# A change to a kernel

A Trainium2 kernel in raw Bass. Each change is traced through the code before it is run; then its result is given, and at the end why.

## The inputs

From the reference program:

~~~python
kernel_name = 'mk_adaln_ffn_d2_seqx_r4_cb9d26'
~~~

The reference program's inputs, by name, type and shape:

~~~text
x: float32 [4, 512, 256]
cond_8: float32 [4, 8]
L0_cond_weight: float32 [8, 256, 256]
L0_cond_mask: float32 [256, 256]
L0_cond_bias: float32 [256]
L0_ffn_router_w: float32 [8, 256]
L0_ffn_expert_weights: float32 [8, 256, 256]
L1_cond_W_base: float32 [256, 256]
L1_cond_b_base: float32 [256]
L1_cond_As: float32 [8, 16, 256]
L1_cond_Bs: float32 [8, 256, 16]
L1_ffn_gate_w: float32 [256, 8]
L1_ffn_exp_gate: float32 [8, 256, 352]
L1_ffn_exp_up: float32 [8, 256, 352]
L1_ffn_exp_down: float32 [8, 352, 256]
L1_ffn_sh_gate: float32 [2, 256, 352]
L1_ffn_sh_up: float32 [2, 256, 352]
L1_ffn_sh_down: float32 [2, 352, 256]
~~~

## The kernel

This version passes the check below. Parts that the changes do not touch are left out, as marked.

~~~python
from contextlib import ExitStack
import concourse.bass as bass
from concourse import mybir
ALU = mybir.AluOpType
ACT = mybir.ActivationFunctionType
AX = mybir.AxisListType
F32 = mybir.dt.float32
F16 = mybir.dt.float16
I32 = mybir.dt.int32
P = 128
HI, LO = 0, 1
PASSES = ((HI, HI), (LO, HI), (HI, LO))
# ... lines 13 to 22 left out
def build_program(nc, cond_gt, cond_er, xT, x, wc, mask, bias0, router, w0, wbase, bias1, lora_a, lora_b,
                  gate, w1, out):
    _, KT, N = xT.shape
    D = KT * P
    B = cond_er.shape[1]
    GH, _, TQ = wc.shape[1:4]
    Q = P // TQ
    E = gate.shape[2]
    S = N // B
    NT = N // P
    TPB = S // P
# ... lines 34 to 38 left out
    FS = [min(P, F - P * f) for f in range(FT)]
    SHARED = NEXP - E
    FLAT = NEXP * WE
    NP = NT
    PIECE = FLAT // NP
    SHARES = 8
    K_TOP = 2
    TILES = (N * K_TOP + E * (P - 1)) // P
    PAD = E // 2
    LOOPS = (TILES - 5) // 2
    TWO = NT // 2
    SF = SHARED * F
    REST = SF % P
    ST = SF // P + 1
    SR = [P] * (ST - 1) + [REST]
    DOWN_PASSES = [((HI, HI), (LO, HI), (HI, LO))] * (ST - 1) + [((HI, HI), (HI, LO))]
    EARLY = 3 * ST + 3
    DOWN = {EARLY + 1: 2}
    WARM = 8
    SCALED = {EARLY + 1: (0, 1), B * ST - 1: (2, 3)}
    ROW = 2 * D
    DUMMY = 2 * P
    ENTRIES = K_TOP * NT
    ND = B // 2
    NTD = ND * TPB
    NTR = NT - NTD
    TWO_D = NTD // 2
    DENSE = slice(0, NTD)
    SORTED = slice(NTD, NT)
    TILES0 = (NTR * P * K_TOP + E * (P - 1)) // P
    BURST = 4
# ... lines 70 to 82 stand in the diff
    slot_rows = nc.dram_tensor("slot_rows", (TILES0 * P, ROW), F16).ap()
    slot_out = nc.dram_tensor("slot_out", (TILES0 * P, D), F32).ap()
    with ExitStack() as ctx:
        def sb(name, shape, dt, where=ctx):
            return where.enter_context(nc.sbuf_tensor(name, shape, dt))
        def sem(name):
            return ctx.enter_context(nc.semaphore(name))
        def flat(ap):
            return ap.rearrange("p a b -> p (a b)")
        xrow = sb("xrow", [P, NT, ROW], F16)
        hs = sb("hs", [P, 2, KT, N], F16)
        x1 = sb("x1", [P, NT, D], F32)
        w1s = sb("w1s", [P, 2, FLAT], F16)
        wls = sb("wls", [P, B, 2, KT, D], F16)
# ... lines 97 to 103 left out
        ident16 = sb("ident16", [P, P], F16)
        before = sb("before", [P, P], F16)
# ... lines 106 to 120 left out
        t1 = sb("t1", [P, NT, E], F32)
        t2 = sb("t2", [P, NT, E], F32)
        lg = sb("lg", [P, NT, E], F32)
        ex = sb("ex", [P, NT, E], F32)
        oh1 = sb("oh1", [P, NT, E], F32)
        oh2 = sb("oh2", [P, NT, E], F32)
        coef = sb("coef", [P, NT, E], F32)
        sel16 = sb("sel16", [P, 2 * NT, E], F16)
        st = sb("st", [P, 9, NT], F32)
        M1, K1, M2, SUM, S2, REC, BIAS, W1, W2 = (st[:, i, :] for i in range(9))
        cnt = sb("cnt", [P, E], I32)
        scan = sb("scan", [P, 2, PAD + E], F32)
        base = sb("base", [P, E], F32)
        idx = sb("idx", [P, 2, NT], I32)
        tef = sb("tef", [1, TILES], F32)
        te = sb("te", [1, TILES], I32)
# ... lines 137 to 143 stand in the diff
        xs = xrow[:].rearrange("p t (a k n) -> p t a k n", a=2, k=KT)
        l0 = ExitStack()
        w0_raw = sb("w0_raw", [P, PAIRS, KT, PW], F32, l0)
        first = ExitStack()
        mask_in = sb("mask_in", [P, KT * D], F32, first)
        stack = sb("stack", [P, Q], F32, first)
        mix = sb("mix", [P, GH * B, Q], F32, first)
        warm = sb("warm", [P, 512], F16, first)
        wacc = sb("wacc", [P, B, KT * D], F32, first)
        first.close()
        second = ExitStack()
        piece = sb("piece", [P, 2, PIECE], F32, second)
        la = sb("la", [P, D], F32, second)
        lb = sb("lb", [P, D], F32, second)
# ... lines 158 to 160 left out
        zrow = sb("zrow", [P, ROW], F16, second)
        second.close()
        l0.close()
        sil = sb("sil", [P, 2, S], F32)
        prod = sb("prod", [P, 2, S], F32)
        yg0 = sb("yg0", [P, K_TOP, TPB, D], F32)
        rows = sb("rows", [P, 2, ROW], F16)
        rT = sb("rT", [P, 2, 2, KT, P], F16)
        ract = sb("ract", [P, 2, 2, F], F16)
        aT = sb("aT", [P, 2, FT, 2, P], F16)
        yb = sb("yb", [P, 2, D], F32)
        acts = sb("acts", [P, 2, ST, 2, S], F16)
        hot_lo = yg0[:].rearrange("p k t d -> p (k t d)").bitcast(F16).rearrange("p (n m) -> p n m", n=ENTRIES)
        hot_hi = wls[:].rearrange("p b a k d -> p (b a k d)")[:, 0:ENTRIES * 2 * TILES].rearrange(
            "p (n a i) -> p n a i", n=ENTRIES, a=2)
        wc_in = x1[:].rearrange("p a b -> p (a b)").rearrange("p (h k q w) -> p h k q w", h=GH, k=KT, q=TQ)
        w0_in = [w0_raw[:, j] for j in range(PAIRS)]
# ... lines 178 to 187 stand in the diff
        bank = [ctx.enter_context(nc.psum_tensor(f"bank{i}", [P, 512], F32)) for i in range(8)]
        bank16 = [b[:].bitcast(F16) for b in bank]
        rank0 = bank[4][:, D:D + NTR * E + E]
        rank1 = bank[6][:, D:D + NT * E + E]
        slot_sums = bank[7][:, D + NT * E:D + NT * E + 2 * TILES]
        names = (
            "s_y",
            "s_mask",
            "s_small",
            "s_lw",
            "s_tok",
            "s_const",
            "s_pool",
# ... lines 201 to 222 left out
            "s_rt0",
            "s_rows0",
# ... lines 225 to 230 left out
            "s_cmb0",
# ... lines 232 to 279 left out
        sm = {n: sem(n) for n in names}
# ... lines 281 to 284 left out
        s_piece = [sem(f"s_piece{c}") for c in range(NP)]
        s_row = [sem(f"s_row{c}") for c in range(2)]
        s_load0 = [sem(f"s_load0{c}") for c in range(DEEP)]
        s_kept0 = [sem(f"s_kept0{c}") for c in range(DEEP)]
        s_top = [sem(f"s_top{c}") for c in range(NTR)]
# ... lines 290 to 292 left out
        PARTS = [slice(0, TPB), slice(TPB, NT)]
        ALL = slice(0, NT)
        block = ctx.enter_context(nc.Block())
        def w_gu(hl, k, g, f):
            full = SF - REST
            o = k * 2 * SF + (g * full + f * P if f < ST - 1 else 2 * full)
            return w1s[:, hl, o:o + (P if f < ST - 1 else 2 * REST)]
        def w_dn(hl, f):
            o = KT * 2 * SF + f * D
            return w1s[:, hl, o:o + D]
# ... lines 303 to 310 left out
        def gate_logits(layer, tiles):
            o = tiles.start * E + (D if layer and tiles.start >= NTD else 0)
            return bank[6 + layer][:, o:o + (tiles.stop - tiles.start) * E]
        def burst(i):
            u = i - BURST_AT
            return range(u * BURST, min((u + 1) * BURST, TILES0)) if 0 <= u < BURSTS else ()
        def turned_rows(i):
            u = burst(i)
            return [t for t in ((*range(2),) if i == BURST_AT else ()) + tuple(s + 2 for s in u) if t < TILES0]
# ... lines 320 to 335 left out
        def _(sp):
            sp.dma_start(ycol[:], cond_gt).then_inc(sm["s_y"], 16)
            for k in range(KT):
                for h in range(GH):
                    sp.dma_start(wc_in[:, h, k], wc[:, h, k]).then_inc(s_wc[h * KT + k], 16)
            sp.dma_start(mask_in[:], mask).then_inc(sm["s_mask"], 16)
            def load_x(c):
                sp.dma_start(x_in[c], xT[:, :, c * S:(c + 1) * S]).then_inc(s_xin[c], 16)
            def load_w0(j):
                sp.dma_start(w0_in[j], w0[:, :, j * PW:(j + 1) * PW]).then_inc(s_w0in[j], 16)
# ... lines 346 to 351 left out
            sp.wait_ge(sm["s_mixed"], B)
            sp.dma_start(x1[:, 0:TPB], x[:, 0:TPB]).then_inc(s_x1[0], 16)
            load_w0(2)
            load_w0(3)
            sp.dma_start(x1[:, TPB:NT], x[:, TPB:NT]).then_inc(s_x1[1], 16)
            sp.wait_ge(sm["s_h"], B * KT)
            sp.wait_ge(sm["s_const"], 1)
            sp.dma_start(la[:], lora_a).then_inc(sm["s_lw"], 16)
            sp.dma_start(lb[:], lora_b).then_inc(sm["s_lw"], 16)
            sp.dma_start(wb_in[:], wbase).then_inc(sm["s_lw"], 16)
            def keep(c):
                sp.wait_ge(sm["s_rows"], (c + 1) * TPB)
                sp.dma_start(token_store[c * S:(c + 1) * S, :].rearrange("(t p) w -> p t w", p=P),
                             xrow[:, c * TPB:(c + 1) * TPB]).then_inc(sm["s_tok"], 16)
# ... lines 366 to 373 stand in the diff
                sp.dma_start(rows0[i % DEEP], slot_rows[i * P:(i + 1) * P, :]).then_inc(s_load0[i % DEEP], 16)
            def keep_out0(i):
                sp.wait_ge(sm["s_y0"], i + 1)
                sp.dma_start(slot_out[i * P:(i + 1) * P, :], yb0[i % DEEP]).then_inc(s_kept0[i % DEEP], 16)
# ... lines 378 to 384 stand in the diff
                if n == 2:
                    clear(TILES0 // 2, TILES0)
            keep(0)
# ... lines 388 to 406 stand in the diff
            for c in range(B):
                for k in range(K_TOP):
                    at = DUMMY + k * N + c * S
                    sp.dma_start(yg[c][:, k], results[at:at + S, :].rearrange("(t p) d -> p t d", p=P)
                                 ).then_inc(s_yg[c], 16)
            for t in range(0, NT, 2):
                sp.wait_ge(sm["s_acc"], t + 2)
                sp.wait_ge(sm["s_cmb"], t + 2)
                sp.dma_start(out[:, t:t + 2], x1[:, t:t + 2]).then_inc(sm["s_out"], 16)
            sp.wait_ge(sm["s_out"], 16 * TWO)
        @block.gpsimd
        def _(pool):
            done = [0]
# ... lines 420 to 433 left out
                           allow_small_or_imprecise_dtypes=True)
            nc.gpsimd.iota(dummy[:, TILES - 1:TILES], [[0, 1]], base=(TILES - 1) % 2 * P, channel_multiplier=1,
                           allow_small_or_imprecise_dtypes=True)
            nc.gpsimd.iota(rank_e[:], [[-1, E]], base=E, channel_multiplier=0, allow_small_or_imprecise_dtypes=True)
            nc.gpsimd.iota(tile_no[:], [[1, TILES], [0, E]], base=0, channel_multiplier=0,
                           allow_small_or_imprecise_dtypes=True)
            nc.gpsimd.memset(scan[:], 0.0)
            nc.gpsimd.memset(sel16[:], 0.0)
            nc.gpsimd.memset(zrow[:], 0.0)
            link(nc.gpsimd.memset(ones16[:], 1.0))
            nc.gpsimd.affine_select(out=ident16[:], in_=ones16[:], compare_op=ALU.is_equal, fill=0.0, base=0,
                                    pattern=[[-1, P]], channel_multiplier=1)
            nc.gpsimd.affine_select(out=before[:], in_=ones16[:], compare_op=ALU.is_gt, fill=0.0, base=0,
# ... lines 447 to 453 stand in the diff
                if share == SHARES - 1:
                    ins.then_inc(sm["s_pclo"], 1)
            def low_parts(n):
# ... lines 457 to 468 stand in the diff
                low_parts(n)
            pool.wait_ge(sm["s_slots0"], 1)
            pool.wait_ge(sm["s_zero"], 16 * 2)
            for t in range(NTR):
                for k in range(K_TOP):
# ... lines 474 to 489 stand in the diff
            pool.wait_ge(sm["s_rowid"], 1)
            def fetch(i):
                if i >= 2:
                    pool.wait_ge(sm["s_ra"], i - 1)
                pool.indirect_dma_start(rows[:, i % 2], None, token_store,
                                        bass.IndirectOffsetOnAxis(row_in[:, i:i + 1], 0)).then_inc(s_row[i % 2], 16)
            def put(i):
                pool.wait_ge(sm["s_ry"], i + 1)
                pool.indirect_dma_start(results, bass.IndirectOffsetOnAxis(row_out[:, i:i + 1], 0),
                                        yb[:, i % 2], None).then_inc(s_put[i % 2], 16)
            for s in range(-4, TILES + 1):
                if known(s + 4):
                    fetch(s + 4)
                if known(s - 1):
                    put(s - 1)
            for t in range(NT):
# ... lines 506 to 509 left out
                nc.gpsimd.tensor_tensor(x1[:, t], x1[:, t], yg[c][:, 0, q], ALU.add).then_inc(sm["s_add1"], 1)
        @block.scalar
        def _(act):
            def h_hi(layer, c):
                act.wait_ge(sm["s_bsc"], 1)
                for o in range(KT):
                    i = layer * B * KT + c * KT + o
                    act.wait_ge(sm["s_h"], i + 1)
                    nc.scalar.activation(hs[:, HI, o, c * S:(c + 1) * S], h_bank(i)[:], ACT.Identity,
                                         bias=b_sc[:, layer, o:o + 1]).then_inc(sm["s_hhi"], 1)
            def w0_hi(j):
                act.wait_ge(s_w0in[j], 16)
                nc.scalar.activation(w0s[:, HI, :, j * PW:(j + 1) * PW], w0_in[j], ACT.Copy,
# ... lines 523 to 532 left out
            nc.scalar.activation(rs[:, :, HI], rin[:], ACT.Copy, scale=SW).then_inc(sm["s_rsp"], 1)
# ... lines 534 to 541 left out
            w0_hi(1)
            h_hi(0, 3)
            w0_hi(2)
            w0_hi(3)
            act.wait_ge(s_x1[0], 16)
            def add_bias(t):
                nc.scalar.activation(x1[:, t], x1[:, t], ACT.Identity, bias=BIAS[:, t:t + 1]).then_inc(sm["s_bias"], 1)
            def tr_hi(m):
                act.wait_ge(sm["s_tr"], m + 1)
                nc.scalar.activation(xs[:, 2 * m:2 * m + 2, HI], turned(m), ACT.Copy, scale=SX).then_inc(sm["s_trhi"], 1)
            def copy_rows(c, tiles=(0, TPB - 1)):
                for t in range(c * TPB + tiles[0], c * TPB + tiles[1] + 1):
                    act.wait_ge(sm["s_rt"], t + 1)
                    nc.scalar.activation(xrow[:, t], bank16[4 + t % 2][:, 0:2 * D],
# ... lines 556 to 566 stand in the diff
                nc.scalar.activation(piece[:, n % 2], piece[:, n % 2], ACT.Copy, scale=SW).then_inc(sm["s_pcsc"], 1)
# ... lines 568 to 578 stand in the diff
                    act.wait_ge(s_kept0[i % DEEP], 16 * (i // DEEP))
                nc.scalar.activation(yb0[i % DEEP], bank[6 + i % 2][:, D:2 * D], ACT.Copy).then_inc(sm["s_y0"], 1)
            def wl_hi(b):
                act.wait_ge(sm["s_wlf"], b + 1)
                nc.scalar.activation(flat(wls[:, b, HI]), wl[:, b % 2], ACT.Copy).then_inc(sm["s_wlhi"], 1)
            for m in range(TWO_D):
                if m == 1:
                    exps(1, PARTS[1], 1.0 / (SH0 * SW))
                if m == 3:
                    h_hi(1, 0)
                split_piece(2 * m)
                if m >= 1:
                    tr_hi(m - 1)
                wl_hi(m)
                if m == 0:
                    act.wait_ge(sm["s_comb"], 2 * E)
                    act.wait_ge(sm["s_r0"], 1)
# ... lines 596 to 612 stand in the diff
            def shared_act(i):
                c, f, p = i // ST, i % ST, side(i)
                M = SR[f]
                gate = bank[2 * p][0:P] if f < ST - 1 else bank[2 * p][REST:2 * REST]
                if i == 0:
                    tr_hi(TWO_D - 1)
                act.wait_ge(sm["s_gu"], i + 1)
                if i >= 2:
                    act.wait_ge(sm["s_prod"], i - 1)
                nc.scalar.activation(sil[0:M, p], gate, ACT.Silu, scale=1.0 / (SH1 * SW)).then_inc(sm["s_sil"], 1)
                if i == 1:
                    h_hi(1, 1)
                if i == 8:
                    copy_rows(1, (0, 1))
                if i == 9:
                    copy_rows(1, (2, 3))
                for t in burst(i)[:1]:
                    out0(t)
                act.wait_ge(sm["s_prod"], i + 1)
                if f == 0 and c >= 2:
                    act.wait_ge(sm["s_dn"], (c - 1) * TPB)
                nc.scalar.activation(acts[0:M, c % 2, f, HI], prod[0:M, p], ACT.Copy).then_inc(sm["s_ahi"], 1)
                for t in burst(i)[1:]:
# ... lines 636 to 666 stand in the diff
                i, q = s + 1, 1 - par
                if known(i):
                    act.wait_ge(sm["s_rg"], i + 1)
                    if again(i):
                        act.wait_ge(sm["s_rprod"], i - 1)
                    nc.scalar.activation(sil[:, q, 0:F], bank[2 * q][:, 0:F], ACT.Silu,
                                         scale=1.0 / (SH1 * SW)).then_inc(sm["s_rsil"], 1)
                    act.wait_ge(sm["s_rprod"], i + 1)
                    if again(i):
                        act.wait_ge(sm["s_rc"], i - 1)
                    nc.scalar.activation(ract[:, q, HI], prod[:, q, 0:F], ACT.Copy).then_inc(sm["s_rhi"], 1)
                i = s - 1
                if known(i):
# ... lines 680 to 682 left out
                    nc.scalar.activation(yb[:, q], bank[6 + q][:, 0:D], ACT.Copy).then_inc(sm["s_ry"], 1)
# ... lines 684 to 686 left out
            for i in range(EARLY, B * ST):
                shared_act(i)
                for c in SCALED.get(i, ()):
                    act.wait_ge(s_yg[c], 16 * K_TOP)
                    act.wait_ge(sm["s_w1"], 1)
                    for t in range(c * TPB, (c + 1) * TPB):
                        y = yg[c][:, 0, t % TPB]
                        nc.scalar.activation(y, y, ACT.Copy, scale=W1[:, t:t + 1]).then_inc(sm["s_scaled"], 1)
        @block.vector
        def _(dve):
# ... lines 697 to 701 left out
            def h_lo(layer, c):
                for o in range(KT):
                    i = layer * B * KT + c * KT + o
                    dve.wait_ge(sm["s_hhi"], i + 1)
                    nc.vector.scalar_tensor_tensor(hs[:, LO, o, c * S:(c + 1) * S], h_bank(i)[:],
                                                   b_sc[:, layer, o:o + 1], hs[:, HI, o, c * S:(c + 1) * S],
# ... lines 708 to 712 left out
            def w0_lo(j):
                dve.wait_ge(sm["s_w0hi"], j + 1)
                cols = slice(j * PW, (j + 1) * PW)
                nc.vector.scalar_tensor_tensor(w0s[:, LO, :, cols], w0_in[j], SW, w0s[:, HI, :, cols],
# ... lines 717 to 731 left out
            nc.vector.scalar_tensor_tensor(rs[:, :, LO].rearrange("p a k e -> p a (k e)"),
                                           rin[:].rearrange("p a k e -> p a (k e)"), SW,
                                           rs[:, :, HI].rearrange("p a k e -> p a (k e)"),
# ... lines 735 to 740 left out
            def per_expert(a):
                return a.unsqueeze(1).to_broadcast([P, NT, E])
# ... lines 743 to 758 left out
            def selected(tiles, s):
                n = NT + (tiles.start if s == "s_sel" else 0)
                nc.vector.tensor_copy(sel16[:, n:n + tiles.stop - tiles.start], t1[:, tiles]).then_inc(sm[s], 1)
            def shares0(part, tiles):
                dve.wait_ge(sm["s_exp"], part + 1)
# ... lines 764 to 776 left out
            def take_logits(layer, part, tiles):
                dve.wait_ge(sm["s_log"], 4 + part if layer else 2 * part + 1)
                at = gate_logits(layer, tiles).rearrange("p (t e) -> p t e", e=E)
                ins = nc.vector.tensor_copy(lg[:, tiles], at)
                ins.then_inc(sm["s_lg"], 1)
                dve.wait_ge(sm["s_lg"], 2 * layer + part + 1)
# ... lines 783 to 791 left out
            def tr_lo(m):
                dve.wait_ge(sm["s_trhi"], m + 1)
                nc.vector.scalar_tensor_tensor(xs[:, 2 * m:2 * m + 2, LO], turned(m), SX, xs[:, 2 * m:2 * m + 2, HI],
# ... lines 795 to 806 left out
            def wl_lo(b):
                dve.wait_ge(sm["s_wlhi"], b + 1)
                nc.vector.tensor_tensor(flat(wls[:, b, LO]), wl[:, b % 2], flat(wls[:, b, HI]),
# ... lines 810 to 840 left out
            def slots0():
                slot_numbers(rank0[:, 0:NTR * E], SORTED)
# ... lines 843 to 848 left out
            def tile_experts0():
                over = prod[0:1, 0, 0:TILES0 * E].rearrange("p (t e) -> p t e", e=E)
                link(nc.vector.tensor_tensor(over, tile_no[:, 0:TILES0],
                                             scan[0:1, 1, PAD:].unsqueeze(1).to_broadcast([1, TILES0, E]), ALU.is_ge))
                link(nc.vector.tensor_reduce(tef[:, 0:TILES0], over, AX.X, ALU.add))
                nc.vector.tensor_scalar(te0[:], tef[:, 0:TILES0], float(E - 1), float(D), ALU.min,
                                        ALU.mult).then_inc(sm["s_idx0"], 1)
            def operand0(i):
                dve.wait_ge(sm["s_t0"], i + 1)
                if i >= 2:
                    dve.wait_ge(sm["s_m0"], i - 1)
                nc.vector.tensor_copy(rT0[:, i % 2].rearrange("p a k n -> p (a k n)").bitcast(F32),
                                      bank[4 + i % 2][:, D:2 * D]).then_inc(sm["s_x0"], 1)
            def combine0(t):
                for k in range(K_TOP):
                    for a in range(2):
                        r = t - NTD + a
                        if k == 0:
                            dve.wait_ge(s_top[r], 16 * K_TOP)
# ... lines 868 to 874 stand in the diff
                slot_numbers(rank1[:, 0:NT * E], ALL)
                link(nc.vector.tensor_copy(idx[:], st[:, 7:9]))
                link(nc.vector.tensor_scalar(idx[:], idx[:], 7, None, ALU.arith_shift_right))
                link(nc.vector.tensor_copy(slot_hi[:], idx[:].rearrange("p k t -> p (k t)")))
                nc.vector.scalar_tensor_tensor(slot_lo[:], slot_hi[:], -float(P),
                                               st[:, 7:9].rearrange("p k t -> p (k t)"),
                                               ALU.mult, ALU.add).then_inc(sm["s_slots"], 1)
                dve.wait_ge(sm["s_slots"], 1)
            def hot_lanes(k):
                for n in range(k * ENTRIES // TPB, (k + 1) * ENTRIES // TPB):
                    nc.vector.tensor_scalar(hot_lo[:, n], lane16[:], slot_lo[:, n:n + 1], None, ALU.is_equal)
            def hot_tiles(step):
                shape = [P, ENTRIES, TILES]
# ... lines 888 to 896 left out
            def slot_tokens():
# ... lines 898 to 904 left out
                link(nc.vector.tensor_scalar(aux_f[:], inv[:, 1], NT + 1.5, -float(N), ALU.is_gt, ALU.mult))
# ... lines 906 to 917 left out
            def combine(t):
                c, q = t // TPB, t % TPB
                dve.wait_ge(sm["s_add1"], t + 1)
                nc.vector.scalar_tensor_tensor(x1[:, t], yg[c][:, 1, q], W2[:, t:t + 1], x1[:, t],
                                               ALU.mult, ALU.add).then_inc(sm["s_cmb"], 1)
            def shared_dve(i):
# ... lines 924 to 941 left out
                low = acts[:, c % 2, f, LO] if f < ST - 1 else acts[REST:2 * REST, c % 2, f, HI]
                nc.vector.tensor_tensor(low, prod[0:M, p], acts[0:M, c % 2, f, HI],
# ... lines 944 to 946 left out
            def accumulate(c, tiles=(), quarters=range(TPB)):
                if c == B - 1:
                    dve.wait_ge(sm["s_cmb"], NT)
                for q in quarters:
                    t = c * TPB + q
                    dve.wait_ge(sm["s_dn"], t + 1)
                    nc.vector.scalar_tensor_tensor(x1[:, t], bank[4 + q][:, 0:D], 1.0 / (SA * SW), x1[:, t],
# ... lines 954 to 958 left out
            for m in range(TWO_D):
# ... lines 960 to 963 left out
                for j in range(PAIRS):
                    n = 2 * (m * PAIRS + j)
                    for h in range(2):
                        e = 2 * j + h
                        for a in range(2):
# ... lines 969 to 973 left out
                            nc.vector.scalar_tensor_tensor(x1[:, t], bank[(n + a) % 4][:, h * D:(h + 1) * D],
                                                           coef[:, t, e:e + 1], x1[:, t], ALU.mult,
# ... lines 976 to 983 left out
                    if m == 2 and j == 0:
                        dve.wait_ge(sm["s_rank0"], 1)
                        groups(rank0[:, NTR * E:])
# ... lines 987 to 1005 left out
            for i in range(EARLY):
                shared_dve(i)
                if i == 9:
                    dve.wait_ge(sm["s_m0"], TILES0)
# ... lines 1010 to 1033 left out
                if i == 14:
                    dve.wait_ge(sm["s_rank"], 1)
                    groups(rank1[:, NT * E:])
# ... lines 1037 to 1047 left out
            def step(s, par):
# ... lines 1049 to 1066 left out
                if known(i):
# ... lines 1068 to 1072 left out
                    nc.vector.tensor_tensor(ract[:, q, LO], prod[:, q, 0:F], ract[:, q, HI],
# ... lines 1074 to 1078 left out
            for i in range(EARLY, B * ST):
# ... lines 1080 to 1083 left out
                elif TPB <= t < 2 * TPB:
# ... lines 1085 to 1087 left out
            for t in range(t, NT):
# ... lines 1089 to 1091 left out
        def _(pe):
            def group(out_ap, terms, s=None):
                for i, (l, r) in enumerate(terms):
                    mm = nc.tensor.matmul(out_ap, l, r, start=(i == 0), stop=(i == len(terms) - 1))
                if s is not None:
                    mm.then_inc(sm[s], 1)
                return mm
# ... lines 1099 to 1102 left out
            for k in range(KT):
                for h in range(GH):
                    pe.wait_ge(s_wc[h * KT + k], 16)
                    for b in range(B):
                        for q in range(TQ):
                            mm = nc.tensor.matmul(bank[b][q * Q:(q + 1) * Q, k * D:(k + 1) * D], mix[:, h * B + b],
                                                  wc_in[:, h, k, q], start=(h == 0), stop=(h == GH - 1))
                        if h == GH - 1 and k == KT - 1:
                            mm.then_inc(sm["s_mixed"], 1)
# ... lines 1112 to 1125 left out
            def logits(layer, c):
                pe.wait_ge(sm["s_hlo"], (layer * B + c + 1) * KT)
                for t in range(c * TPB, (c + 1) * TPB):
                    mm = group(gate_logits(layer, slice(t, t + 1)),
                               [(hs[:, a, k, t * P:(t + 1) * P], rs[:, layer, b, k, :])
                                for k in range(KT) for a, b in PASSES])
                if c % 2 == 1 or (layer == 0 and c == 0):
                    mm.then_inc(sm["s_log"], 1)
# ... lines 1134 to 1141 left out
            def lora(b):
# ... lines 1143 to 1145 left out
                for k in range(KT):
                    mm = nc.tensor.matmul(bank[7][:, k * D:(k + 1) * D], la[:, k * P:(k + 1) * P], lbw[:, b % 2],
                                          start=True, stop=True)
                mm.then_inc(sm["s_lora"], 1)
            def transposes(m):
                if m < TWO_D:
                    pe.wait_ge(sm["s_comb"], (m + 1) * 2 * E)
                else:
                    pe.wait_ge(sm["s_cmb0"], (m - TWO_D + 1) * 2 * K_TOP)
                    pe.wait_ge(sm["s_prod"], ND * ST - 1 + (m - TWO_D) // 2)
                if m == 0:
                    pe.wait_ge(sm["s_bias"], 2)
                    pe.wait_ge(sm["s_lg"], 2)
                elif m < TWO_D:
                    pe.wait_ge(sm["s_trlo"], m)
                for a in range(2):
# ... lines 1162 to 1178 stand in the diff
                nc.tensor.matmul(out_ap[:, 0:n * E], before[:], sel[:, NT * E:(NT + n) * E], start=True, stop=False)
                for d in range(1, n):
                    nc.tensor.matmul(out_ap[:, 0:n * E], ones16[:], sel[:, (NT - d) * E:(NT + n - d) * E],
                                     start=False, stop=(d == n - 1))
                for t in range(NT, NT + n):
                    mm = nc.tensor.matmul(out_ap[:, n * E:n * E + E], ones16[:], sel[:, t * E:(t + 1) * E],
                                          start=(t == NT), stop=(t == NT + n - 1))
                mm.then_inc(sm[s], 1)
            def token_rows(c, tiles):
                for t in range(c * TPB + tiles[0], c * TPB + tiles[1] + 1):
                    if t >= 2:
                        pe.wait_ge(sm["s_rows"], t - 1)
                    for a in range(2):
                        for k in range(KT):
                            o = (a * KT + k) * P
                            mm = nc.tensor.transpose(bank16[4 + t % 2][:, o:o + P], hs[:, a, k, t * P:(t + 1) * P],
                                                     ident16[:])
                    mm.then_inc(sm["s_rt"], 1)
            def layer1_input(c):
                pe.wait_ge(sm["s_trlo"], (c + 1) * TPB // 2)
# ... lines 1199 to 1205 stand in the diff
                    pe.wait_ge(sm["s_acc"], (c - ND) * TPB + KT)
                project1(c)
            for m in range(TWO_D):
                for j in range(PAIRS):
                    if m == 0:
                        pe.wait_ge(sm["s_w0lo"], j + 1)
                        if j < 2:
                            pe.wait_ge(sm["s_hlo"], (j + 2) * KT)
                    for a in range(2):
                        n = 2 * (m * PAIRS + j) + a
                        if n >= 4:
                            pe.wait_ge(sm["s_comb"], 2 * (n - a - 4) + 3 + a)
                        t = 2 * m + a
                        group(bank[n % 4][:], [(hs[:, x, k, t * P:(t + 1) * P], w0s[:, y, k, j * PW:(j + 1) * PW])
                                               for k in range(KT) for x, y in PASSES], "s_ffn")
                    if j == (m == 0):
                        lora(m)
                    if m == 0 and j == 1:
# ... lines 1224 to 1233 stand in the diff
                            layer1_input(0)
                        if j == 2:
                            pe.wait_ge(sm["s_hlo"], (B + 1) * KT)
                            token_rows(0, (0, 1))
                        if j == 3:
                            pe.wait_ge(sm["s_wlf"], B)
                            logits(1, 0)
                            token_rows(0, (2, 3))
            def down(c, parts=(range(ST),), quarters=range(TPB)):
                for part in parts:
                    pe.wait_ge(sm["s_alo"], c * ST + part[-1] + 1)
                    for q in quarters:
                        if part[0] == 0:
                            if c == 0:
                                pe.wait_ge(sm["s_rows"], ND * TPB)
# ... lines 1249 to 1251 left out
                            if c == 1:
                                pe.wait_ge(sm["s_hlo"], (B + ND + 1) * KT)
                        for f in part:
                            for n, (a, b) in enumerate(DOWN_PASSES[f]):
                                mm = nc.tensor.matmul(bank[4 + q][:, 0:D],
                                                      acts[:, c % 2, f, a, q * P:(q + 1) * P], w_dn(b, f),
                                                      start=(f == 0 and n == 0), stop=(f == ST - 1 and n == 1))
                        if part[-1] == ST - 1:
                            mm.then_inc(sm["s_dn"], 1)
            def gate_up(i, between=None):
                c, f, p = i // ST, i % ST, side(i)
                if i in (ND * ST, ND * ST + 1):
                    pe.wait_ge(sm["s_trlo"], TWO_D + 2 * (i - ND * ST) + 2)
                if i == 0:
                    pe.wait_ge(sm["s_pclo"], -(-SHARED * WE // PIECE))
                if i >= 2:
                    pe.wait_ge(sm["s_prod"], i - 1)
                else:
                    pe.wait_ge(sm["s_comb"], NTD * E - 4 + 4 * i)
                for g in range(2 if f < ST - 1 else 1):
                    if g and between is not None:
                        transposes(between)
                    mm = group(bank[2 * p + g][0:P if f < ST - 1 else 2 * REST],
                               [(w_gu(a, k, g, f), hs[:, b, k, c * S:(c + 1) * S])
                                for k in range(KT) for a, b in PASSES])
                mm.then_inc(sm["s_gu"], 1)
            def operand_rows(i):
                pe.wait_ge(s_load0[i % DEEP], 16 * (i // DEEP + 1))
                if i >= 2:
                    pe.wait_ge(sm["s_x0"], i - 1)
                for a in range(2):
                    for k in range(KT):
                        o = (a * KT + k) * P
                        mm = nc.tensor.transpose(bank16[4 + i % 2][:, 2 * D + o:2 * D + o + P],
                                                 rows0[i % DEEP][:, o:o + P], ident16[:])
                mm.then_inc(sm["s_t0"], 1)
            def sorted_tile(i, expert_at):
# ... lines 1289 to 1291 left out
                group(bank[6 + i % 2][:, D:2 * D],
                      [(rT0[:, i % 2, a, k], w1s[:, b, bass.ds(expert_at + (W0 + k * E * D), D)])
# ... lines 1294 to 1298 left out
            def inverse():
                pe.wait_ge(sm["s_hot"], 1)
                for n in range(ENTRIES):
                    mm = nc.tensor.matmul(slot_sums, hot_lo[:, n],
                                          hot_hi[:, n].rearrange("p a i -> p (a i)"),
                                          start=(n == 0), stop=(n == ENTRIES - 1))
                mm.then_inc(sm["s_inv"], 1)
# ... lines 1306 to 1309 left out
            for i in range(EARLY):
# ... lines 1311 to 1329 left out
                for t in burst(i):
                    sorted_tile(t, places0[t % BURST])
                    if t + 2 < TILES0:
# ... lines 1333 to 1344 left out
                if i == 12:
                    pe.wait_ge(sm["s_acc"], ND * TPB)
# ... lines 1347 to 1350 left out
                if i == 14:
                    ranks(rank1, NT, "s_rank", "s_sel")
                if i == 18:
                    inverse()
            def step(s, par, down_at, gate_at):
                q = 1 - par
                i = s + 2
                if known(i):
# ... lines 1359 to 1361 left out
                    for a in range(2):
                        for k in range(KT):
                            o = (a * KT + k) * P
                            mm = nc.tensor.transpose(bank16[4][:, o:o + P], rows[:, par, o:o + P], ident16[:])
                    mm.then_inc(sm["s_ra"], 1)
                i = s - 1
                if known(i):
# ... lines 1369 to 1371 left out
                    group(bank[6 + q][:, 0:D],
                          [(aT[0:FS[f], q, f, a], w1s[0:FS[f], b, bass.ds(down_at + (KT * 2 * F + f * D), D)])
                           for f in range(FT) for a, b in PASSES], "s_rd")
                i = s
                if known(i):
                    pe.wait_ge(sm["s_rlo"], i + 1)
                    for f in range(FT):
                        for a in range(2):
                            o = (2 * f + a) * P
                            mm = nc.tensor.transpose(bank16[5][0:FS[f], o:o + P],
                                                     ract[:, par, a, f * P:f * P + FS[f]], ident16[:])
                    mm.then_inc(sm["s_rc"], 1)
                i = s + 2
                if known(i):
                    pe.wait_ge(sm["s_rx"], i + 1)
                    for g, done in enumerate(("s_rg", "s_ru")):
                        group(bank[2 * par + g][:, 0:F],
                              [(rT[:, par, a, k], w1s[:, b, bass.ds(gate_at + (k * 2 + g) * F, F)])
# ... lines 1390 to 1412 left out
def kernel(x, cond_8, L0_cond_weight, L0_cond_mask, L0_cond_bias, L0_ffn_router_w, L0_ffn_expert_weights,
# ... lines 1414 to 1418 left out
    Bb, S, D = x.shape
    N, KT = Bb * S, D // P
    E, R, _ = L1_cond_As.shape
# ... lines 1422 to 1472 left out
    return r.results[0]["out"].reshape(P, N // P, D).transpose(1, 0, 2).reshape(Bb, S, D)
~~~

## The check

Each version is built for the chip and then run in the instruction-level simulator with its race detector on. The run must end, and the outputs must be finite and agree with the reference within bounds. A version can fail by a data race, a semaphore race, a deadlock, NaN or inf, wrong values, a read of memory that it has not written, or a refusal by the build. The simulator fills memory that was never written with NaN and refuses most reads of bytes that still belong to an earlier tile.

## Change 1, to the kernel above

~~~diff
--- before.py
+++ after.py
@@ -70,13 +70,11 @@
     BURST_AT = 2
     BURSTS = -(-TILES0 // BURST)
     DEEP = 4
+    SPLIT_AT = {0: (8, 2), 2: (9, 0), 3: (9, 1), 4: (10, 0), 5: (10, 1), 6: (11, 0), 7: (11, 1), 8: (12, 0),
+                10: (12, 1), 12: (13, 2), 14: (14, 2), 16: (15, 2)}
+    PIECE_AT = {3: 9, 10: 10, 17: 11}
     W0 = FLAT - KT * E * D
-    YG3 = W0 - K_TOP * TPB * D
-    ROWS0 = YG3 - DEEP // 2 * ROW
-    YB0 = ROWS0 - 2 * D
-    FREE = YB0 // PIECE
-    KEPT = -(-W0 // PIECE)
-    ORDER = [*range(FREE), *range(KEPT, NP), *range(FREE, KEPT)]
+    KEPT = W0 // PIECE
     w1_flat = w1.rearrange("p e w -> p (e w)")
     token_store = nc.dram_tensor("token_store", (N, ROW), F16).ap()
     results = nc.dram_tensor("results", (DUMMY + K_TOP * N, D), F32).ap()
@@ -137,7 +135,6 @@
         te4 = sb("te4", [1, LOOPS, 4], I32)
         exp_warm = sb("exp_warm", [1, 1], F32)
         rT0 = sb("rT0", [P, 2, 2, KT, P], F16)
-        yb_near = sb("yb_near", [P, 2, D], F32)
         idx0 = sb("idx0", [P, K_TOP, NTR], I32)
         part0 = sb("part0", [P, K_TOP, NTR], F32)
         te0 = sb("te0", [1, TILES0], I32)
@@ -178,10 +175,8 @@
         w0s = w1s[:, :, W0:FLAT].rearrange("p a (k w) -> p a k w", k=KT)
         x_in = [w1s[:, hl, FLAT - 4 * KT * PW - (n + 1) * 2 * KT * S:FLAT - 4 * KT * PW - n * 2 * KT * S].bitcast(F32)
                 .rearrange("p (k w) -> p k w", k=KT) for hl in range(2) for n in range(2)]
-        rows0 = [w1s[:, b % 2, ROWS0 + b // 2 * ROW:ROWS0 + (b // 2 + 1) * ROW] for b in range(DEEP)]
-        yb0 = [yb_near[:, b] for b in range(2)] + [w1s[:, b, YB0:YB0 + 2 * D].bitcast(F32) for b in range(2)]
-        yg_top = [[yg0[:, k] for k in range(K_TOP)],
-                  [w1s[:, k, YG3:W0].bitcast(F32).rearrange("p (t d) -> p t d", t=TPB) for k in range(K_TOP)]]
+        rows0 = [hs[:, a, k, (ND + 1) * S:(ND + 2) * S] for a in range(2) for k in range(KT)]
+        yb0 = [hs[:, a, k, ND * S:(ND + 1) * S].bitcast(F32) for a in range(2) for k in range(KT)]
         YW = 2 * K_TOP * TPB * D
         yg = [yg0[:]] + [w1s[:, HI, FLAT - (n + 1) * YW:FLAT - n * YW].bitcast(F32)
                          .rearrange("p (k t d) -> p k t d", k=K_TOP, t=TPB) for n in range(B - 1)]
@@ -366,8 +361,7 @@
             def load_piece(n):
                 if n >= 2:
                     sp.wait_ge(sm["s_pclo"], n - 1)
-                i = ORDER[n]
-                sp.dma_start(piece[:, n % 2], w1_flat[:, i * PIECE:(i + 1) * PIECE]).then_inc(s_piece[n], 16)
+                sp.dma_start(piece[:, n % 2], w1_flat[:, n * PIECE:(n + 1) * PIECE]).then_inc(s_piece[n], 16)
             def load_rows0(i):
                 if i >= DEEP:
                     sp.wait_ge(sm["s_t0"], i - DEEP + 1)
@@ -378,7 +372,7 @@
             def clear(first, end):
                 sp.dma_start(slot_rows[first * P:end * P, :].rearrange("(t p) w -> p t w", p=P),
                              zrow[:].unsqueeze(1).to_broadcast([P, end - first, ROW])).then_inc(sm["s_zero"], 16)
-            for n in range(FREE - 2):
+            for n in range(8):
                 load_piece(n)
                 if n == 1:
                     clear(0, TILES0 // 2)
@@ -388,19 +382,19 @@
             sp.wait_ge(sm["s_placed"], 16 * K_TOP * NTR)
             for i in range(DEEP):
                 load_rows0(i)
-            load_piece(FREE - 2)
+            load_piece(8)
+            for i in range(DEEP, DEEP + 2):
+                load_rows0(i)
             for i in range(TILES0):
-                if i + DEEP < TILES0:
-                    load_rows0(i + DEEP)
+                if i + DEEP + 2 < TILES0:
+                    load_rows0(i + DEEP + 2)
                 keep_out0(i)
-                if i == BURST:
-                    load_piece(FREE - 1)
-            for n in range(FREE, NP):
-                if n == FREE + 1:
-                    keep(1)
+                if i in PIECE_AT:
+                    load_piece(PIECE_AT[i])
+            keep(1)
+            for n in range(9 + len(PIECE_AT), NP):
                 load_piece(n)
-                if n == NP - 2:
-                    keep(2)
+            keep(2)
             keep(3)
             sp.wait_ge(s_put[0], 16 * ((TILES + 1) // 2))
             sp.wait_ge(s_put[1], 16 * (TILES // 2))
@@ -447,7 +441,7 @@
                                     pattern=[[1, P]], channel_multiplier=-1).then_inc(sm["s_const"], 1)
             def low_part(n, share):
                 part = slice(share * PIECE // SHARES, (share + 1) * PIECE // SHARES)
-                at = slice(ORDER[n] * PIECE + part.start, ORDER[n] * PIECE + part.stop)
+                at = slice(n * PIECE + part.start, n * PIECE + part.stop)
                 if share == 0:
                     pool.wait_ge(sm["s_pcsc"], n + 1)
                 ins = nc.gpsimd.tensor_tensor(w1s[:, LO, at], piece[:, n % 2, part], w1s[:, HI, at], ALU.subtract)
@@ -457,12 +451,14 @@
                 for share in range(SHARES):
                     low_part(n, share)
             def place(t, k):
-                pool.wait_ge(sm["s_rows0"], t + 1)
+                pool.wait_ge(sm["s_rows0"], t // 2 + 1)
                 pool.indirect_dma_start(slot_rows, bass.IndirectOffsetOnAxis(idx0[:, k, t:t + 1], 0),
                                         xrow[:, NTD + t], None).then_inc(sm["s_placed"], 16)
             def take(t):
+                if t >= TPB:
+                    pool.wait_ge(sm["s_cmb0"], K_TOP * 2 * ((t - TPB) // 2 + 1))
                 for k in range(K_TOP):
-                    pool.indirect_dma_start(yg_top[t // TPB][k][:, t % TPB], None, slot_out,
+                    pool.indirect_dma_start(yg0[:, k, t % TPB], None, slot_out,
                                             bass.IndirectOffsetOnAxis(idx0[:, k, t:t + 1], 0)
                                             ).then_inc(s_top[t], 16)
             for n in range(4):
@@ -474,16 +470,16 @@
                     place(t, k)
                     i = t * K_TOP + k
                     low_part(4 + i // SHARES, i % SHARES)
-            for n in range(6, FREE):
+            for n in range(6, 12):
                 low_parts(n)
             for b in range(DEEP):
                 pool.wait_ge(s_kept0[b], 16 * len(range(b, TILES0, DEEP)))
             for t in range(TPB):
                 take(t)
-            low_parts(FREE)
+            low_parts(12)
             for t in range(TPB, NTR):
                 take(t)
-            for n in range(FREE + 1, NP):
+            for n in range(13, NP):
                 low_parts(n)
             pool.wait_ge(sm["s_pclo"], NP)
             pool.wait_ge(sm["s_tok"], 16 * B)
@@ -556,11 +552,9 @@
                                          ACT.Copy).then_inc(sm["s_rows"], 1)
             def piece_hi(n):
                 act.wait_ge(s_piece[n], 16)
-                if ORDER[n] >= KEPT:
+                if n >= KEPT:
                     act.wait_ge(sm["s_m0"], TILES0)
-                elif ORDER[n] >= FREE:
-                    act.wait_ge(sm["s_cmb0"], K_TOP * NTR)
-                nc.scalar.activation(w1s[:, HI, ORDER[n] * PIECE:(ORDER[n] + 1) * PIECE], piece[:, n % 2], ACT.Copy,
+                nc.scalar.activation(w1s[:, HI, n * PIECE:(n + 1) * PIECE], piece[:, n % 2], ACT.Copy,
                                      scale=SW).then_inc(sm["s_pchi"], 1)
             def piece_scaled(n):
                 act.wait_ge(sm["s_pchi"], n + 1)
@@ -568,11 +562,11 @@
             def split_piece(n):
                 piece_hi(n)
                 piece_scaled(n)
-            def copy_rows0(tiles):
-                for t in tiles:
-                    act.wait_ge(sm["s_rt0"], t - NTD + 1)
-                    nc.scalar.activation(xrow[:, t], bank16[4 + t % 2][:, 0:2 * D],
-                                         ACT.Copy).then_inc(sm["s_rows0"], 1)
+            def copy_rows0(pair):
+                act.wait_ge(sm["s_rt0"], pair + 1)
+                nc.scalar.activation(xrow[:, NTD + 2 * pair:NTD + 2 * pair + 2],
+                                     bank16[4 + pair % 2][:, 0:2 * ROW].rearrange("p (t w) -> p t w", t=2),
+                                     ACT.Copy).then_inc(sm["s_rows0"], 1)
             def out0(i):
                 act.wait_ge(sm["s_m0"], i + 1)
                 if i >= DEEP:
@@ -596,17 +590,17 @@
                     add_bias(0)
                     add_bias(1)
                 if m == 1:
-                    copy_rows0(range(NTD, NTD + TPB))
+                    copy_rows0(0)
+                    copy_rows0(1)
                     act.wait_ge(s_x1[1], 16)
                     act.wait_ge(sm["s_r0"], 2)
                 if m + 1 < TWO_D:
                     add_bias(2 * m + 2)
                     add_bias(2 * m + 3)
                 if m == 1:
-                    copy_rows0(range(NTD + TPB, NT))
-                if m >= 2:
-                    for t in range(NTD + (m - 2) * TPB, NTD + (m - 1) * TPB):
-                        add_bias(t)
+                    copy_rows0(2)
+                if m == 2:
+                    copy_rows0(3)
                 if m == 3:
                     copy_rows(0)
                 split_piece(2 * m + 1)
@@ -636,31 +630,26 @@
                     out0(t)
             for i in range(EARLY):
                 shared_act(i)
-                if i in (2, 4):
-                    piece_hi(FREE - 3 + i // 2)
-                if i in (3, 5):
-                    piece_scaled(FREE - 3 + i // 2)
-                if i in (8, 10):
-                    piece_hi(FREE - 4 + i // 2)
-                if i in (9, 11):
-                    piece_scaled(FREE - 4 + i // 2)
+                if i in (0, 1):
+                    for t in range(NTD + i * TPB, NTD + (i + 1) * TPB):
+                        add_bias(t)
+                if i in SPLIT_AT:
+                    n, whole = SPLIT_AT[i]
+                    if whole != 1:
+                        piece_hi(n)
+                    if whole != 0:
+                        piece_scaled(n)
                 if i == 10:
                     exps(2, DENSE, 1.0 / (SH1 * SW))
                 if i == 11:
                     tr_hi(4)
-                    piece_hi(FREE + 2)
                     tr_hi(5)
-                    piece_scaled(FREE + 2)
                     h_hi(1, 2)
                     tr_hi(6)
                     tr_hi(7)
                     h_hi(1, 3)
                 if 12 <= i < 16:
                     copy_rows(2 + (i - 12) // 2, (i % 2 * 2, i % 2 * 2 + 1))
-                if i in (12, 14, 16):
-                    piece_hi(FREE + 3 + (i - 12) // 2)
-                if i in (13, 15, 17):
-                    piece_scaled(FREE + 3 + (i - 12) // 2)
                 if i == 15:
                     exps(3, SORTED, 1.0 / (SH1 * SW))
             def step(s, par):
@@ -868,7 +857,7 @@
                             dve.wait_ge(sm["s_bias"], t + a + 1)
                         else:
                             dve.wait_ge(sm["s_cmb0"], K_TOP * (t - NTD) + a + 1)
-                        nc.vector.scalar_tensor_tensor(x1[:, t + a], yg_top[r // TPB][k][:, r % TPB],
+                        nc.vector.scalar_tensor_tensor(x1[:, t + a], yg0[:, k, r % TPB],
                                                        part0[:, k, r:r + 1], x1[:, t + a], ALU.mult,
                                                        ALU.add).then_inc(sm["s_cmb0"], 1)
             def slots():
@@ -1162,17 +1151,17 @@
                     for k in range(KT):
                         mm = nc.tensor.transpose(turned(m)[:, a, k], x1[:, 2 * m + a, k * P:(k + 1) * P], ident[:])
                 mm.then_inc(sm["s_tr"], 1)
-            def rows_of_layer0(tiles):
+            def rows_of_layer0(pair):
                 pe.wait_ge(sm["s_hlo"], B * KT)
-                for t in tiles:
-                    if t >= NTD + 2:
-                        pe.wait_ge(sm["s_rows0"], t - NTD - 1)
+                if pair >= 2:
+                    pe.wait_ge(sm["s_rows0"], pair - 1)
+                for t in range(2):
                     for a in range(2):
                         for k in range(KT):
-                            o = (a * KT + k) * P
-                            mm = nc.tensor.transpose(bank16[4 + t % 2][:, o:o + P], hs[:, a, k, t * P:(t + 1) * P],
-                                                     ident16[:])
-                    mm.then_inc(sm["s_rt0"], 1)
+                            o = ((t * 2 + a) * KT + k) * P
+                            at = (NTD + 2 * pair + t) * P
+                            mm = nc.tensor.transpose(bank16[4 + pair % 2][:, o:o + P], hs[:, a, k, at:at + P], ident16[:])
+                mm.then_inc(sm["s_rt0"], 1)
             def ranks(out_ap, n, s, after):
                 pe.wait_ge(sm[after], 1 if n < NT else 2)
                 sel = sel16[:].rearrange("p t e -> p (t e)")
@@ -1199,7 +1188,7 @@
                 pe.wait_ge(sm["s_wllo"], c + 1)
                 if c == 0:
                     pe.wait_ge(sm["s_slots0"], 1)
-                    pe.wait_ge(sm["s_rows0"], NTR)
+                    pe.wait_ge(sm["s_rows0"], NTR // 2)
                 if c == 1:
                     pe.wait_ge(sm["s_rows"], TPB)
                 if c >= ND:
@@ -1224,10 +1213,12 @@
                         logits(0, B - 1)
                     if j == 1 and m >= 1:
                         transposes(m - 1)
-                    if m == 1:
-                        rows_of_layer0(range(NTD + 2 * j, NTD + 2 * j + 2))
+                    if m == 1 and j != 2:
+                        rows_of_layer0(min(j, 2))
+                    if m == 2 and j == 2:
+                        rows_of_layer0(3)
                     if m == 2 and j == 0:
-                        pe.wait_ge(sm["s_rows0"], NTR)
+                        pe.wait_ge(sm["s_rows0"], 3)
                         ranks(rank0, NTR, "s_rank0", "s_sel0")
                     if m == 3:
                         if j == 0:
~~~

### Trace

1. Hunks in order.
- Constants: `SPLIT_AT`, `PIECE_AT` new; `YG3`, `ROWS0`, `YB0`, `FREE`, `ORDER` gone; `KEPT` rounds down.
- `yb_near` removed.
- `rows0`, `yb0` become views of `hs`; `yg_top` removed.
- `load_piece` in natural order; SP loop reordered around `s_t0`, `s_y0`, `s_pclo`, `s_rows`.
- `low_part` natural order; `place` waits `s_rows0` per pair; `take` writes `yg0` only, waits `s_cmb0`; Pool order of `low_parts`.
- `piece_hi` loses its `s_cmb0` wait; `copy_rows0` per pair, `2 * ROW` columns of banks 4/5.
- ACT: `copy_rows0` placement, sorted `add_bias` moved, pieces by `SPLIT_AT`.
- `combine0` reads `yg0`.
- PE: `rows_of_layer0(pair)`; `s_rows0` waits rescaled; pair 3 moved to `m == 2, j == 2`.

2. Sizes. `slot_rows` rows are `ROW = 2 * D` fp16 and `DEEP = 4` must match `2 * KT` views, so KT = 2, D = 256, ROW = 512. `bank[b]` and `h_hi(0, 3)` give B = 4, ND = 2. `keep`/`copy_rows(1, (2, 3))` give TPB = 4, S = 512, NT = NP = 16, NTD = NTR = 8, TWO_D = 4. `bank[n % 4][:]` with PW = 512 and PAIRS = 4 gives E = 8. TILES0 = (2048 + 1016) // 128 = 23, BURSTS = 6, bursts at i = 2..7. Old code has `split_piece` up to 7 and then `piece_hi(FREE - 2)`, so FREE = 10.

3. Shapes of the views. `rows0[b]` is 512 fp16 = ROW; `yb0[b]` is 512 fp16 bitcast to 256 fp32 = D, at element offset 1024, 4-byte aligned. `bank16[...][:, 0:2 * ROW]` is 1024 fp16, exactly one 2 KiB bank. All legal.

4. The full-bank write now covers fp32 columns 256..511 of banks 4 and 5. `rank0 = bank[4][:, D:D + 72]` lies there. Pair 2 goes to bank 4; `ranks` follows `pe.wait_ge(sm["s_rows0"], 3)`, the copy of pair 2. Pair 3 goes to bank 5, after `s_rows0 >= 2` (copy of pair 1). So `rank0` is not overwritten. `layer1_input(0)` waits `s_slots0` and `s_rows0 >= 4`. Whether pairs 0 and 1 meet `h_bank` or `turned(m)` in the upper halves depends on left-out lines.

5. Does pair 3 close a cycle? ACT at m == 2 runs `split_piece(4)`, `tr_hi(1)`, `wl_hi(2)`, then `copy_rows0(3)` waiting `s_rt0 >= 4` from PE (m 2, j 2). That PE group has n = 20, 21 and waits `s_comb` for groups 16 and 17 from DVE, which needs biases 4, 5, issued at m == 1. `groups(rank0...)` at (2, 0) needs `s_rank0`, needing only three copies. `split_piece(4)` needs `s_pclo >= 3`, Pool's first four `low_parts`. Pool's `place(6, ·)` waits `s_rows0 >= 4`, preceded by `low_part(4, ·)` and `low_part(5, 0..3)`, needing `split_piece(5)`, which ACT issues right after `copy_rows0(3)` and which needs of Pool only `s_pclo >= 4`, not its later work. The chain resolves.

6. `rows0` over `hs` chunk 3 (layer-0 data). Readers on PE: `logits(0, 3)`, pairs 2 and 3. SP waits `s_placed >= 16 * 2 * 8` before `load_rows0(0)`; `place(7, ·)` waited `s_rows0 >= 4`, behind `s_rt0 = 4` on the last transpose of pair 3, and matmuls complete in program order. Ordered. Loads 4 and 5 wait `s_t0 >= 1, 2`, from `turned_rows(2)` = 0..5; `operand_rows(2)` waits `s_x0 >= 1`. Load i+6 waits `s_t0 >= i + 3`, issued after `sorted_tile(i)`, then `keep_out0(i)`. No cycle among these.

7. `yb0` over chunk 2: `out0(0)` waits `s_m0 >= 1`, later on PE than pairs 0 and 1. The earlier readers are done.

8. Later overwrite of chunk 2 by `h_hi(1, 2)` at i == 11: it writes `hs[:, HI, o, 1024:1536]` = `yb0[0]`, `yb0[1]`; `h_lo` writes `yb0[2]`, `yb0[3]`. The last readers are the DMAs `keep_out0(19..22)`. Is there a chain? `h_hi(1, 2)` waits `s_h` from `layer1_input(2)`, which waits `s_trlo >= 6`; `tr_hi(4)` before it waits `s_tr >= 5`; `transposes(4)` waits `s_cmb0 >= 4`; `combine0` waits `s_top`; `take` follows Pool's `wait_ge(s_kept0[b], 16 * len(...))` for all b. Ordered through semaphores. Chunk 3: its last readers `operand_rows(19..22)` precede `s_m0 = 23`, hence `keep_out0(22)`, hence the same chain. Closed.

9. Piece stream against bursts. SP: piece 8 waits `s_pclo >= 7`; ACT splits 8 after `shared_act(0)`. Piece 8 on SP follows `s_placed` full and four loads; none needs ACT beyond m == 3. Piece 9 after `keep_out0(3)`; `out0(0..3)` sit in `shared_act(2)`, then `piece_hi(9)`. Piece 10 follows `keep_out0(10)` and waits `s_pclo >= 9`; `out0(8..11)` are in `shared_act(4)`, `piece_hi(10)` after. Before `keep_out0(10)` SP issues `load_rows0(16)`, waiting `s_t0 >= 13`, transposed after `sorted_tile(10)` in burst i = 4; that needs load 12, issued before `keep_out0(6)`. `out0(11)` waits `s_kept0[3] >= 32` (keep 7), issued earlier. Piece 11 follows `keep_out0(17)`, `s_pclo >= 10`; `out0(16..19)` in `shared_act(6)`; `out0(19)` needs keep 15. `piece_hi(11)` then runs. `out0(22)` needs keep 18, after piece 11's issue, satisfied. `gate_up(0)` needs pieces below `SHARED * WE`; if that were above 9 it would stall, but the old order gave at most 8 by then.

10. Tail. Pool: `low_parts(11)` after ACT i = 7, kept waits, `take(0..3)`, `low_parts(12)` waits `s_pcsc >= 13` (ACT after `shared_act(10)`), then `take(4..7)` waits `s_cmb0 >= 4, 4, 8, 8`. `combine0(8)` reads slots 0, 1 with four increments, `combine0(10)` slots 2, 3; the reuse of `yg0` is ordered. SP: `keep(1)` now precedes `load_piece(12)` and waits `s_rows >= 8`. ACT does `copy_rows(1, (0, 1))` in `shared_act(8)`, then `piece_hi(12)` after `shared_act(8)`, waiting `s_piece[12]`. `copy_rows(1, (2, 3))`, which brings `s_rows` to 7 and 8, is in `shared_act(9)`, later on the same ACT queue. Count: `copy_rows(0)` gives 4, i == 8 gives 6, i == 9 gives 8. So SP stands at `s_rows >= 8` with value 6; ACT stands at `s_piece[12] >= 16`, whose DMA SP issues only after `keep(1)`. In the passing code `load_piece(FREE)` came before `keep(1)` (`if n == FREE + 1`), serving the `piece_hi` at i == 8; the change reverses that. No other printed line increments `s_rows` or `s_piece[12]`. The cycle holds on every schedule.

11. `piece_hi(n >= KEPT)` waits `s_m0 >= 23` before overwriting `w0s`; FLAT is not printed, and rounding down covers the straddling piece. The moved `add_bias` is guarded by `s_bias >= t + a + 1` in `combine0`, with the increment order unchanged.

12. Weighing. The aliasing of `hs` closes through `s_placed`, `s_m0` and `s_kept0`; the upper halves of banks 4 and 5 rest partly on left-out lines and leave a small chance of an earlier race. The wait cycle of step 10 between SP's `keep(1)` and ACT's `piece_hi(12)` is certain, so the run is expected to stop in a deadlock.

Verdict before the run: it deadlocks (chance of passing: 3 in 100).

### Result

The version deadlocked.

~~~text
DeadlockException: Deadlock detected!
simulate(): machine quiescent with 25 timeline(s) still parked — deadlock:
  core 0 I-1143: parked on SemWait { wait: SyncWait { sync_type: semaphore, id: 211, ant_name: Some("s_piece12"), wait_mode: sem_ge_imm, wait_value: Some(16), wait_reg: None }, receive_overhead_ns: 4 }
  core 0 I-1892: parked on SemWait { wait: SyncWait { sync_type: semaphore, id: 162, ant_name: Some("s_sil"), wait_mode: sem_ge_imm, wait_value: Some(10), wait_reg: None }, receive_overhead_ns: 11 }
  core 0 I-190: parked on SemWait { wait: SyncWait { sync_type: semaphore, id: 152, ant_name: Some("s_rows"), wait_mode: sem_ge_imm, wait_value: Some(8), wait_reg: None }, receive_overhead_ns: 0 }
  core 0 I-4096: parked on SemWait { wait: SyncWait { sync_type: semaphore, id: 163, ant_name: Some("s_prod"), wait_mode: sem_ge_imm, wait_value: Some(10), wait_reg: None }, receive_overhead_ns: 29 }
  core 0 I-464: parked on SemWait { wait: SyncWait { sync_type: semaphore, id: 141, ant_name: Some("s_pcsc"), wait_mode: sem_ge_imm, wait_value: Some(13), wait_reg: None }, receive_overhead_ns: 35 }
[cut]
~~~

## Trying a fix

Step 10 found this: `s_piece12` at 16 is `piece_hi(12)`, and `s_rows` at 8 is `keep(1)`, which stands before `load_piece(12)`. The repair issues that load first and keeps `keep(1)` directly behind it. The waits on `s_sil`, `s_prod` and `s_pcsc` likely only follow.

~~~diff
--- before.py
+++ after.py
@@ -392,7 +392,8 @@
                 if i in PIECE_AT:
                     load_piece(PIECE_AT[i])
-            keep(1)
             for n in range(9 + len(PIECE_AT), NP):
                 load_piece(n)
+                if n == 9 + len(PIECE_AT):
+                    keep(1)
             keep(2)
             keep(3)
~~~

`load_piece(12)` needs only `s_pclo >= 11`, so ACT can pass i == 8 and bring `s_rows` to 8 at i == 9. The loads of pieces 13 to 15 then follow their low parts. The remaining risk is left-out: `take(4)` now stands behind `low_parts(12)`, which needs ACT at i == 10. A `combine0` on DVE before `shared_dve(10)` that needs tile 4 would deadlock. A race over `hs` or banks 4 and 5 could also have been hidden. Chance of passing: 72 in 100.

The patched version passed the check.

The run confirms the order for the simulator (the patched version was not run on a chip). The patch cures the wait cycle and keeps the rest of the change; only piece 12's load moves ahead of `keep(1)`. "follow their low parts" is false: `load_piece(13)` to `load_piece(15)` wait for `s_pclo` 12 to 14, the low parts of pieces 11 to 13. The `combine0` risk was a guess at left-out lines; no deadlock came.

## Why change 1 failed

The rule comes from the code: a wait holds back everything after it in that engine's stream, so a load that ACT awaits cannot stand behind a wait for later ACT work. The original kernel had `keep(1)` too, protected by `if n == FREE + 1`. A chip would hang as well (not run): the Trainium skill, "Debugging Trainium Hangs", lists unsatisfiable semaphore waits as a cause of hangs.

The trace in hindsight. The verdict before the run was right, and step 10 decided it. Step 5 has one false count: "`s_pclo >= 3`, Pool's first four `low_parts`"; each `low_parts` adds 1, so three reach it. Its finding stands. Step 9 sets the limit for `gate_up(0)` one too high: piece 8 is split only after `shared_act(0)`, which waits for `gate_up(0)`, so `s_pclo` can reach at most 8 by then, and a need above 8, not 9, would already stall.

Step 2 inferred the sizes from usage. Steps 4 and 12 left the upper halves of banks 4 and 5 to left-out lines, and steps 9 and 11 lacked `SHARED * WE` and `FLAT`. The patched version keeps the full-bank writes, the `hs` views and `KEPT`, and its pass settles these doubts for the simulator only. No second fault showed.

To carry over. When a change reorders loads and waits in an engine's stream, take each wait that now precedes a load, find the instruction whose increment reaches its value, and check that this instruction does not depend on that load, either through an earlier wait on its own engine or through a chain of waits over other engines.
